# A change to a kernel

A Trainium2 kernel in Tile. Each change is traced through the code before it is run; then its result is given, and at the end why.

## The inputs

From the reference program:

~~~python
kernel_name = 'mk_gnn_preln_d1_gnn_r16_673c24'
~~~

The reference program's inputs, by name, type and shape:

~~~text
x: float32 [1024, 512]
src: int32 [16384]
dst: int32 [16384]
L0_gnn_cond: float32 [16, 256, 512]
L0_gnn_bn_w: float32 [512]
L0_gnn_bn_b: float32 [512]
L0_gnn_gcn_in_w: float32 [512, 512]
L0_gnn_gcn_in_b: float32 [512]
L0_gnn_gcn_out_w: float32 [512, 512]
L0_gnn_gcn_out_b: float32 [512]
L0_gnn_Wq: float32 [4, 512, 512]
L0_gnn_Wk: float32 [4, 512, 512]
L0_gnn_Wv: float32 [4, 512, 512]
L0_gnn_Wo: float32 [4, 512, 512]
L0_gnn_ln2_w: float32 [4, 512]
L0_gnn_ln2_b: float32 [4, 512]
L0_gnn_ln3_w: float32 [4, 512]
L0_gnn_ln3_b: float32 [4, 512]
L0_gnn_geglu_w: float32 [4, 512, 4096]
L0_gnn_geglu_b: float32 [4, 4096]
L0_gnn_ffo_w: float32 [4, 2048, 512]
L0_gnn_ffo_b: float32 [4, 512]
~~~

## The kernel

This version passes the check below. Parts that the changes do not touch are left out, as marked.

~~~python
from contextlib import ExitStack, contextmanager, nullcontext
from itertools import islice
import concourse.bass as bass
import concourse.tile as tile
from concourse import mybir
from concourse.masks import make_identity
from concourse._compat import with_exitstack
F32 = mybir.dt.float32
F16 = mybir.dt.float16
BF16 = mybir.dt.bfloat16
F32R = mybir.dt.float32r
I32 = mybir.dt.int32
# ... lines 13 to 16 left out
P = 128
# ... lines 18 to 49 left out
):
    nc = tc.nc
    pin = tc.keep_in_program_order
# ... lines 53 to 55 left out
    L = Wq.shape[0]
# ... lines 57 to 59 left out
    NB = N // P
    KC = D // P
    HP = H // 2
    ET = E // P
    NPG = N // BS
    NG = NB
    R = DFF // D
    MB = M // P
    assert (D, DC, DH, NPG) == (512, 512, 64, 64) and M == 256
    const = ctx.enter_context(tc.tile_pool(name="const", bufs=1))
    slots = ctx.enter_context(tc.tile_pool(name="slots", bufs=35))
    work = ctx.enter_context(tc.tile_pool(name="work", bufs=10))
    hpool = ctx.enter_context(tc.tile_pool(name="hpool", bufs=1))
    rows = ctx.enter_context(tc.tile_pool(name="rows", bufs=1))
    small = ctx.enter_context(tc.tile_pool(name="small", bufs=4))
    dram = ctx.enter_context(tc.tile_pool(name="dram", bufs=1, space=bass.MemoryType.DRAM))
    psum = ctx.enter_context(tc.tile_pool(name="psum", bufs=8, space=bass.MemoryType.PSUM))
# ... lines 77 to 86 left out
    def in_order(engine):
        traced = nc.cur_bb.bb.instructions
        n = len(traced)
        before = next((i for i in reversed(traced) if i.engine == engine), None)
        yield
        for i in traced[n:]:
            if i.engine == engine:
                if before is not None:
                    tc.add_manual_dep(i, before.name, mybir.DependencyInfo(
                        mybir.DependencyClass.NoSync, mybir.DependencyReason.DATA))
                before = i
    @contextmanager
    def behind_traced(*engines):
        traced = nc.cur_bb.bb.instructions
        n = len(traced)
        last = {e: next(i for i in reversed(traced) if i.engine == e) for e in engines}
# ... lines 103 to 107 left out
    def expect_none(label):
        with behind_traced(mybir.EngineType.PE):
            tc.mark_branch_hint_location(label, "LikelyTaken", [mybir.EngineType.PE])
    def bank(name):
        return psum.tile([P, 512], F32, tag="bank", name=name)
    def t512(name, dtype=F32):
        return work.tile([P, 512], dtype, tag="t512", name=name)
    def slot(name):
        return slots.tile([P, 2, 512], F32, tag="slot", name=name)
    def slots_of(n, name):
        return [slot(f"{name}_{i}") for i in range(n)]
# ... lines 119 to 126 left out
    def share(wide):
        shared.close()
        pool = shared.enter_context(tc.tile_pool(name="shared", bufs=2 if wide else 3))
        share.columns, share.pool = 3 * D // 2 if wide else D, pool
    def three_halves(name):
        return share.pool.tile([P, share.columns], F32, tag="gs2", name=name)
    def load_row(vec, offset, name):
        t = three_halves(name)[:, :D]
# ... lines 135 to 178 left out
    def scaled(xts, mv, rstd, name, to=None):
        xns = []
        for i, xt in enumerate(xts):
            xn = to[i] if to else t512(f"xn_{name}_{i}")
            scaled.last = nc.vector.tensor_scalar(xn, xt, mv[:, 2 * i:2 * i + 1],
                                                  rstd[:, i:i + 1], OP.subtract, OP.mult)
            xns.append(xn)
        return xns
# ... lines 187 to 206 left out
    LN2W, LN2B, LN3W, LN3B = (i * L * KC for i in range(4))
# ... lines 208 to 212 left out
    cond_dram = dram.tile([NG, 3, 2, P, 1024], F32, name="cond_dram")
# ... lines 214 to 216 left out
    def turn_cond(g, by=(0, 1), each=lambda ins: ins):
        t = slots_of(2, f"ct_0_{g}")
        for i, ctile in enumerate(raw_conds.pop(g)):
            pt = four(transposed(ctile, f"cond_{g}_{i}", each))
            for k in range(2):
                to, of = t[k][:, :, i * P:(i + 1) * P], pt[:, 2 * k:2 * k + 2, :]
                if by[k]:
                    nc.vector.tensor_copy(to, of)
                else:
                    nc.scalar.copy(to, of)
# ... lines 227 to 236 left out
        of = cond[2 * g:2 * g + 2].rearrange("a m c -> (a m) c").bitcast(U16)
# ... lines 238 to 244 left out
    def join_cond(g):
        t = slots_of(2, f"ct_0_{g}")
        for k, of in enumerate(raw_conds.pop(g)):
# ... lines 248 to 251 left out
            else:
                nc.scalar.copy(to, planes)
        raw_x[0, g] = t
    def fetch_cond(g):
        if g in BY_QUEUE:
            raw_conds[g] = [t512(f"cq_{g}_{k}") for k in range(KC)]
# ... lines 258 to 260 left out
        elif g < NG:
            raw_conds[g] = [t512(f"cond_{g}_{i}") for i in range(2 * MB)]
# ... lines 263 to 272 left out
    def load_parts(l, g):
        if g < NG:
# ... lines 275 to 281 left out
    def left_parts(x, name, t=None, between=None, third_behind=None):
        parts = [slots_of(len(x), f"{n}_{name}") for n in ("ah", "al", "as")]
        for h, l, s, x in zip(*parts, x):
# ... lines 285 to 289 left out
            if t:
                with tc.issue_after(third_behind.ins) if third_behind else nullcontext():
# ... lines 292 to 313 left out
    def right_flow(x, name, to):
        h, l, s = (slot(f"{n}_{name}") for n in ("bh", "bl", "bs"))
# ... lines 316 to 324 left out
    def split_cond(g, behind=None):
        if g < NG:
            conds[g] = [[], [], []]
            for i, x in enumerate(raw_x.pop((0, g))):
                with tc.issue_after(behind.ins) if behind and i else nullcontext():
# ... lines 330 to 335 left out
    def plain(to, left, c, right, of=range(KC)):
# ... lines 337 to 339 left out
    class Twelve:
        def __init__(self, name, left, c, right, to, by):
            self.name, self.left, self.c, self.right = name, left, c, right
            self.to, self.by = to, by
        def multiply(self, which, start, stop):
            left, right = self.left[which], self.right[which]
            for k in range(KC):
                pin(nc.tensor.matmul(self.bank,
# ... lines 348 to 352 left out
        def begin(self):
# ... lines 354 to 357 left out
        def end(self):
            self.multiply(2, False, True)
            if self.by:
                nc.vector.tensor_copy(self.to(), self.bank)
            else:
                nc.scalar.copy(self.to(), self.bank)
    def staggered(units, beside):
        for i, u in enumerate(units):
            u.begin()
# ... lines 367 to 379 left out
    def keys(l, g, wk, n=0, by=(0, 1)):
        to = blocks_in(kTs, g, f"kT_{l}_{g}")
        return [Twelve(f"k_{l}_{g}_{c}", wk, c, conds[g], to(c), by[c % 2]) for c in range(n, KC)]
    def values(l, g, wv, n=0, by=(0, 1)):
        to = blocks_in(vs, g, f"v_{l}_{g}")
        return [Twelve(f"v_{l}_{g}_{c}", conds[g], c, wv, to(c), by[c % 2])
# ... lines 386 to 388 left out
    gp = graph.enter_context(tc.tile_pool(name="graph", bufs=1))
# ... lines 390 to 394 left out
    for nb in range(NB):
# ... lines 396 to 401 left out
    ids_f = slot("ids_f").rearrange("p a b -> p (a b)")
# ... lines 403 to 409 left out
    at = 0
    for vec in (ln2_w, ln2_b, ln3_w, ln3_b):
        nc.gpsimd.dma_start(prow[at:at + L * KC, :], vec.rearrange("l (k p) -> (l k) p", p=P))
        at += L * KC
    for vec in (bn_w, bn_b):
        nc.gpsimd.dma_start(prow[at:at + KC, :], vec.rearrange("(k p) -> k p", p=P))
        at += KC
# ... lines 417 to 463 left out
    nc.scalar.copy(edges_t, pe[:, :2 * P].rearrange("p (a b) -> p a b", a=2))
# ... lines 465 to 471 left out
    ids_made = nc.scalar.copy(ids, ids_f)
    (_, load_act, load_pe, load_dve, _), (unsorted,) = nc.values_load_multi_w_load_instructions(total_out, min_val=0,
                                                                   max_val=2 * P)
# ... lines 475 to 498 left out
    for nb, xn in enumerate(scaled(xb, mean, root, "x", xb)):
# ... lines 500 to 510 left out
    nc.scalar.copy(cols, pc[:, :n_cols])
    nc.scalar.copy(gcols, pg[:, :P])
# ... lines 513 to 551 left out
        for _ in project_steps(*args):
# ... lines 553 to 563 left out
    sums = slot("sums")
# ... lines 565 to 580 left out
    acc, counted = {}, {}
# ... lines 582 to 584 left out
    def count(t):
# ... lines 586 to 591 left out
        for j in touched(t):
# ... lines 593 to 605 left out
            if done:
                nc.scalar.copy(counts[j // 2][:, :, j % 2 * HALF:(j % 2 + 1) * HALF], to)
                counted[j] = t
        for j, when in list(counted.items()):
            if t - when >= 8:
                if j % 2:
                    degrees(j // 2, C[j // 2], t512(f"part_{j // 2}"))
                    save_counts(j // 2)
                del counted[j]
    def count_any():
# ... lines 616 to 620 left out
        to, key, keys_of = hall[:, 0, :ET], hall[:, 0, ET:2 * ET], hall[:, 0, 2 * ET:4 * ET]
# ... lines 622 to 626 left out
        for pair in range(NB // 2):
            for q in range(2):
                d, of = 2 * pair + q, keys_of[:, q * ET:(q + 1) * ET]
# ... lines 630 to 642 left out
            for q in range(2):
                d = 2 * pair + q
                for i in range(2):
                    nc.scalar.copy(whole[q][:, i, :], banks[2 * q + i])
# ... lines 647 to 649 left out
                nc.scalar.copy(C[d].bitcast(F32R), whole[q])
# ... lines 651 to 669 left out
    steps = (step for nb in range(NB)
             for step in project_steps(nb, h0T, w_in, "in",
                                       lambda nb, ph: nc.scalar.copy(hs_in[nb], ph)))
    turn_cond(1, (0, 0))
    begun = {n: slots_of(2, f"{n}_begun") for n in ("k0", "v0", "k1")}
    def begin(n, c, left, right):
        a = bank(f"begun_{n}_{c}")
        plain(a, left, c, right)
        nc.scalar.copy(begun[n][c // 2][:, c % 2, :], a)
    with tc.issue_after(shifted_last.ins):
        for c in range(2):
            begin("k0", c, raw_wk, raw_x[0, 0])
    with ExitStack() as behind:
        for begun_by in (scaled_last, shifted_last):
            behind.enter_context(tc.issue_after(begun_by.ins))
        for t in range(ET):
            if t % (ET // (NB * KC)) == 0:
                next(steps)
            count(t)
            if t % 10 == 4 and t // 10 < EARLY:
                turn_by_queue(t // 10, t512)
            if t == ET - 6:
                expect_none("stray")
        for _ in steps:
# ... lines 694 to 697 left out
        begin("k1", 0, raw_wk, raw_x[0, 1])
        first_v = bank("begun_v0")
        with tc.issue_after(load_dve.ins):
            for j in counted:
                if j % 2:
                    degrees(j // 2, C[j // 2], t512(f"part_{j // 2}"))
# ... lines 704 to 706 left out
        value_last = next(i for i in reversed(nc.cur_bb.bb.instructions)
                          if i.engine == mybir.EngineType.PE)
    last = small.tile([P, NB], F32, tag=f"rs_y{NB}", name="last_deg", bufs=4)[:, :1]
    nc.vector.tensor_copy(last, pdeg[:, NB - 1:NB])
    with tc.If(unsorted > 0, label="stray"):
        count_any()
        first = next(i for i in nc.cur_bb.bb.instructions if i.engine == mybir.EngineType.PE)
# ... lines 714 to 746 left out
                        nc.tensor.matmul(pas[d // 4][k][:, c0:c0 + P],
                                         part[s][:, k * P:(k + 1) * P], by_sources(left)[:, s, :],
                                         start=False, stop=False, skip_group_check=True)
    graph.close()
    parts_pool = graph.enter_context(tc.tile_pool(name="parts", bufs=NB))
    high_rows = [parts_pool.tile([P, 512], F32, tag="high", name=f"high_{nb}") for nb in range(NB)]
    parts_in = of_twelve_bits(high_rows), of_twelve_bits(rows_of("hs_low"))
    for nb in range(NB):
        own, hi = hs_in[nb], high_rows[nb]
        nc.scalar.mul(parts_in[0][nb], own, root[:, nb:nb + 1])
        nc.vector.scalar_tensor_tensor(parts_in[1][nb], own, root[:, nb:nb + 1], hi, OP.mult,
                                       OP.subtract)
        if nb == 0:
            nc.scalar.copy(begun["v0"][0][:, 0, :], first_v)
            rsqrt(last, "deg_last", to=root[:, NB - 1:NB])
    def into_h(d, pa):
        nc.vector.scalar_tensor_tensor(h[d], pa, root[:, d:d + 1], h[d], OP.mult, OP.add)
    def acc_tile(name):
        return accs.tile([P, 512], F32, tag="acc", name=name)
    def turn(xn, to_halves, c0, wcol, bcol, name, by=(0, 1), each=lambda ins: ins):
        pt = transposed(xn, name, each)
        for k in range(KC):
            to = to_halves[k // 2][:, k % 2, c0:c0 + P]
            of = pt[:, k * P:(k + 1) * P]
            w, b = cols[:, wcol + k:wcol + k + 1], cols[:, bcol + k:bcol + k + 1]
            if by[k % 2]:
                nc.vector.tensor_scalar(to, of, w, b, OP.mult, OP.add)
            else:
                nc.scalar.activation(to, of, AF.Identity, bias=b, scale=w)
    def planes_of(t):
# ... lines 777 to 784 stand in the diff
        planes = xn.bitcast(U16).rearrange("p (w k n) -> p w k n", w=2, n=P)
        for i, to in enumerate(to_halves):
            words = to.bitcast(U16)[:, :, 2 * c0:2 * (c0 + P)]
            copy(words.rearrange("p k (n w) -> p w k n", w=2), planes[:, :, 2 * i:2 * i + 2, :])
    def scale_columns(to_halves, wcol, bcol, by=(0, 1), at=slice(0, 4 * P)):
        for k in range(KC):
            to = to_halves[k // 2][:, k % 2, at]
            w, b = cols[:, wcol + k:wcol + k + 1], cols[:, bcol + k:bcol + k + 1]
            if by[k % 2]:
                nc.vector.tensor_scalar(to, to, w, b, OP.mult, OP.add)
            else:
                nc.scalar.activation(to, to, AF.Identity, bias=b, scale=w)
    class Across:
        def __init__(self, t, name):
            self.t, self.name, self.turned = t, name, None
        def send(self):
            self.turned, self.t = self.t, t512(f"pT_{self.name}")
            send_across(self.turned, self.t)
        def land(self):
            if self.turned is not None:
                nc.vector.tensor_copy(words_of(self.t), planes_of(self.turned))
    def scores(l, g, qT, kT, between=None):
        c0 = (g % 4) * P
        probs = {}
        banks = [bank(f"sc_{l}_{g}_{u}") for u in range(4)]
        for c2 in range(2):
            for a in range(2):
                for j in range(2):
                    pj = slice(j * DH, (j + 1) * DH)
                    for b in range(2):
                        pin(nc.tensor.matmul(
# ... lines 816 to 827 left out
        def soften(u):
            ps3 = banks[u].rearrange("p (a m) -> p a m", a=2)
            pr = t512(f"pr_{l}_{g}_{u}")
# ... lines 831 to 842 left out
        with in_order(mybir.EngineType.Activation):
# ... lines 844 to 850 left out
    def mix(l, g, probs, v, hooks, each=pin, by=(0, 1)):
        po = bank(f"po_{l}_{g}")
        def weigh(c2, pTs):
            for a in range(2):
                c = 2 * c2 + a
                for b in range(2):
                    for m in range(MB):
                        for j in range(2):
                            n0 = c * P + b * NPG
                            at = (a * MB + m) * P + b * NPG
                            each(nc.tensor.matmul(
                                po[j * DH:(j + 1) * DH, n0:n0 + NPG],
                                v[b][:, m, c * P + j * DH:c * P + (j + 1) * DH],
                                pTs[j][:, at:at + NPG],
                                start=(m == 0), stop=(m == MB - 1)))
        turned = [], []
        for u in range(4):
            pT = probs[u].t
            if probs[u].turned is None:
                pt, pT = transposed(pT, f"pr_{l}_{g}_{u}", each), t512(f"pT_{l}_{g}_{u}")
                if by[u % 2]:
                    nc.vector.tensor_copy(pT, pt)
                else:
                    nc.scalar.copy(pT, pt)
# ... lines 875 to 879 left out
        parts = high, low, third = [t512(f"o{n}_{l}_{g}") for n in "hls"]
# ... lines 881 to 888 left out
        for which, to in enumerate((y, y, x)):
# ... lines 890 to 899 left out
    def out_parts(l, wo):
        high = four_wide(f"oh_{l}")
        low = slots_of(2, f"ol_{l}")
        third = [acc_tile(f"os_{l}_{c}") for c in range(HP)]
# ... lines 904 to 919 left out
    def stage(x, to, name):
        t = three_halves(f"gs2_{name}")
# ... lines 922 to 927 left out
    def staged(l):
        def columns(c, n):
            return geglu_w[l][2 * n * P:2 * (n + 1) * P, c:c + M if c % DFF == 0 else c + P]
        def fetch(j):
            if j < 2:
                tiles = [acc_tile(f"gp_{l}_{j}_{n}") for n in range(2)]
# ... lines 934 to 936 left out
            else:
                tiles = [acc_tile(f"gx_{l}_{j}_{k}") for k in range(2)]
# ... lines 939 to 978 left out
    class HalfWeights:
# ... lines 980 to 982 left out
        def load(self, j):
            parts = slots_of(3, f"gp_{self.l}_{j}")
            for i, t in enumerate(parts):
                self.last = nc.sync.dma_start(self.tall(t),
                                              half_dram[j, :, :, i].rearrange("n p f -> p n f"))
            self.parts[j] = [self.tall(t) for t in parts]
        def tall(self, t):
            return flat(t).rearrange("p (k f) -> p k f", k=KC)
    class Half(Twelve):
        def __init__(self, name, left, c, right, emit):
            self.name, self.left, self.c, self.right, self.emit = name, left, c, right, emit
        def multiply(self, which, start, stop):
            for k in range(KC):
                right = self.right[k // 2][which]
                pin(nc.tensor.matmul(self.bank,
# ... lines 998 to 1005 left out
    def halves(l, half, weights, right, f):
        def of_column(c):
            cv = l * 2 * DFF // P + c
            gate = t512(f"gg_{l}_{half}_{c}")
# ... lines 1010 to 1017 left out
            return [Half(f"g{j}_{l}_{half}_{c}", weights.parts[j], c, right, emit)
# ... lines 1019 to 1024 left out
    def right_beside(name, x, h, s):
        low = slot(f"gl_{name}")
        nc.scalar.mul(h.bitcast(F32R), x, INWARD / TINY)
        less = [t512(f"gt_{name}_{k}") for k in range(2)]
        for k in range(2):
            nc.scalar.mul(less[k], h[:, k, :], TINY)
        for k in range(2):
            yield low
            pin(nc.vector.scalar_tensor_tensor(low.bitcast(F32R)[:, k, :], x[:, k, :], 1.0 / TINY,
                                               h[:, k, :], OP.mult, OP.subtract))
            pin(nc.gpsimd.tensor_tensor(s.bitcast(F32R)[:, k, :], low[:, k, :], less[k],
                                        OP.subtract))
    def split_left(x, h, l, s, t):
        yield pin(nc.scalar.mul(h.bitcast(F32R), x, INWARD * TINY))
        split_left.low = pin(nc.vector.scalar_tensor_tensor(l.bitcast(F32R), h, -1.0 / TINY, x,
                                                            OP.mult, OP.add))
        yield split_left.low
        for at in range(0, x.shape[-1], 512):
            h_at, l_at, s_at = (t[:, at:min(at + 512, x.shape[-1])] for t in (h, l, s.bitcast(F32R)))
            split_left.last = pin(t.tensor_tensor(s_at, h_at, l_at, OP.subtract))
# ... lines 1045 to 1047 left out
    class Chunk:
        def __init__(self, l, r, c):
            self.n, self.c = f"{l}_{r}_{c}", c
            self.cv = l * 2 * DFF // P + r * KC + c
            self.x = [flat(slot(f"gxa_{self.n}")), t512(f"gxb_{self.n}")]
# ... lines 1053 to 1060 left out
        def sums(self):
            a, b, last = (columns_of(x) for x in self.x)
            for to, x, y, op in ((a[:, 3], a[:, 2], b[:, 1], OP.add),
# ... lines 1064 to 1066 left out
                pin(nc.gpsimd.tensor_tensor(to, x, y, op))
        def split_steps(self, low, t):
            if low:
                last = three_halves(f"gs2_{self.n}")
                all_to = [[t512(f"g{n}b_{self.n}") for n in "hls"],
                          [last[:, i * M:(i + 1) * M] for i in range(3)]]
            else:
                all_to = [[flat(slot(f"g{n}a_{self.n}")) for n in "hls"]]
# ... lines 1075 to 1078 left out
            for flow in flows:
                next(flow)
            yield
            while flows:
                flow = flows.pop(0)
                if next(flow, None):
# ... lines 1085 to 1089 left out
        def multiply(self, i, which, to, start, stop):
            for k in range(2):
                pin(nc.tensor.matmul(to, self.part(i, which)[:, k, :],
# ... lines 1093 to 1095 left out
        def begin(self, i):
# ... lines 1097 to 1100 left out
        def scale(self, i):
            to = self.begin(i)
            pin(nc.scalar.mul(to, to, 1.0 + TINY))
        def scale_onto(self, i, term):
            to = self.banks.get(i)
            if to is None:
                to = self.begin(i)
            pin(nc.vector.scalar_tensor_tensor(to, to, 1.0 + TINY, term, OP.mult, OP.add))
# ... lines 1109 to 1112 left out
        def gate(self, to, of):
            cg = self.cv + DFF // P
            pin(nc.scalar.activation(to, of, AF.Gelu, bias=gcols[:, cg:cg + 1]))
# ... lines 1116 to 1118 left out
        def end_first(self):
            self.s1 = acc_tile(f"gs1_{self.n}")
            pin(nc.scalar.copy(self.s1, self.end(0)))
        def steps(self, sum_next, begun=False):
            n, bias = self.n, gcols[:, self.cv:self.cv + 1]
            def add(to, x, y):
                pin(nc.vector.tensor_tensor(to, x, y, OP.add))
# ... lines 1126 to 1133 left out
            u2, u3 = (acc_tile(f"g{x}_{n}") for x in ("u2", "u3"))
# ... lines 1135 to 1142 left out
            g1 = acc_tile(f"g1_{n}")
            if begun:
                self.begin(2)
# ... lines 1146 to 1153 left out
            g0 = acc_tile(f"g0_{n}")
# ... lines 1155 to 1158 left out
            pin(nc.vector.scalar_tensor_tensor(f0, a, bias, g0, OP.add, OP.mult))
            yield
            pin(nc.vector.scalar_tensor_tensor(f1, d, bias, g1, OP.add, OP.mult))
            self.f.store(self.c)
    class StagedChunk(Chunk):
        def __init__(self, l, c):
# ... lines 1165 to 1167 left out
            for i, t in enumerate(long):
                nc.sync.dma_start(self.blocks(flat(t)), self.home(slice(0, 4), i))
# ... lines 1170 to 1174 left out
        def load_rest(self):
            short = [t512(f"gb{i}_{self.n}") for i in range(3)]
            for i, t in enumerate(short):
                nc.sync.dma_start(self.blocks(t), self.home(slice(4, 6), i))
            end = three_halves(f"gs2_{self.n}")[:, :3 * M]
# ... lines 1180 to 1182 left out
    class Gated:
        def __init__(self, l, r):
            self.n, self.r, self.tiles = f"{l}_{r}", r, []
        def of(self, c):
            if c == len(self.tiles):
                self.tiles.append(slot(f"fT_{self.n}_{c}"))
# ... lines 1189 to 1193 left out
    class Output:
        def __init__(self, l):
            self.l, self.raw, self.f, self.raw_w, self.w, self.banks = l, {}, {}, {}, {}, {}
        def fetch(self, n):
            if n < 2 * UNITS:
                s, u = divmod(n, UNITS)
                self.raw[n] = slot(f"fr_{self.l}_{n}")
# ... lines 1201 to 1204 left out
        def fetch_w(self, u):
            if u < UNITS:
                self.raw_w[u] = slot(f"wff_{self.l}_{u}")
                nc.sync.dma_start(self.raw_w[u], ffo_w[self.l][2 * u * P:2 * (u + 1) * P, :].rearrange(
                    "(k p) f -> p k f", p=P))
        def split_w(self, u):
            x, name = self.raw_w.pop(u), f"wff_{self.l}_{u}"
            h, l, s = self.w[u] = [slot(f"{n}_{name}") for n in ("bh", "bl", "bs")]
            pin(nc.scalar.mul(twelve_bits(h), x, INWARD / TINY))
            yield
            for k in range(2):
                pin(nc.vector.scalar_tensor_tensor(
# ... lines 1217 to 1219 left out
                pin(nc.vector.scalar_tensor_tensor(
# ... lines 1221 to 1225 left out
        def products(self, n):
            s, u = divmod(n, UNITS)
            left, right = self.f.pop(n), self.w[u]
            for b in range(4):
# ... lines 1230 to 1232 left out
                for which, to in enumerate((y, y, x)):
                    if which:
                        yield
                    for k in range(2):
                        pin(nc.tensor.matmul(
# ... lines 1238 to 1245 left out
    class Rows:
        def __init__(self, l, half, x):
            self.x, self.n, self.parts = x, f"ln2_{l}_{half}", [[], [], []]
        def high(self, i):
            for n, part in zip("hls", self.parts):
                part.append(slot(f"b{n}_{self.n}_{i}"))
# ... lines 1252 to 1262 left out
    class QueryWeights:
# ... lines 1264 to 1269 left out
        def rest(self, i):
            for n, part in zip("ls", self.parts[1:]):
                part.append(slot(f"a{n}_wq_{self.l}_{i}"))
# ... lines 1273 to 1277 left out
    def queries(l, half, wq, rows, by):
        to = blocks_in(qTs, half, f"qT_{l}_{half}")
        return [Twelve(f"q_{l}_{half}_{c}", wq.parts, c, rows.parts, to(c), by[c % 2])
                for c in range(KC)]
    qTs = {}
    xns, wq = {}, None
# ... lines 1284 to 1293 left out
    def scale_first(half, root):
        blocks = range(4 * half, 4 * half + 4)
        xns.update(zip(blocks, scaled([h[nb] for nb in blocks], mv_first[half], root,
                                      f"ln2_0_{4 * half}")))
        scale_first.last = scaled.last
    def scaled_by_act(blocks, mv, root, name):
# ... lines 1300 to 1303 left out
        def scale(*which, to=None):
            for i in which or range(n):
                nb = blocks[i]
                xns[nb] = to[i] if to else t512(f"xn_{name}_{nb}")
                nc.scalar.activation(xns[nb], h[nb], AF.Identity, bias=less[:, i:i + 1],
# ... lines 1309 to 1321 left out
    def turn_first(l, blocks, by=((0, 1),)):
        for i, nb in enumerate(blocks):
            xn, c0 = xns.pop(nb), nb % 4 * P
            turn(xn, lnT[nb // 4], c0, LN2W + l * KC, LN2B + l * KC, f"ln2_{l}_{nb}",
                 by[i % len(by)], pin)
# ... lines 1327 to 1332 left out
    accs = ctx.enter_context(tc.tile_pool(name="accs", bufs=6))
    wos = ctx.enter_context(tc.tile_pool(name="wos", bufs=1))
    for n in range(EARLY, len(BY_QUEUE) * KC):
        turn_by_queue(n, acc_tile)
# ... lines 1337 to 1340 left out
    def load_counts():
        again = [t.bitcast(F32R).rearrange("p a b -> p (a b)") for t in slots_of(NB, "ce")]
        for to, of in zip(again, c_dram):
            nc.gpsimd.dma_start(to, of.rearrange("p d n -> p (d n)"))
        nc.sync.dma_start(dinv_dram.rearrange("n p -> p n"), dinv)
        row = [t512(f"dinv_{half}") for half in range(2)]
# ... lines 1347 to 1351 left out
    def load_base():
        pairs = slots_of(NB // 2, "base")
        for i, pair in enumerate(pairs):
            nc.sync.dma_start(pair, base_dram[2 * i:2 * i + 2].rearrange("n p d -> p n d"))
# ... lines 1356 to 1365 left out
    class RowsInTurn(dict):
        def __init__(self, name):
            self.name = name
        def take(self, nb):
            pair = slot(f"{self.name}_{nb // 2}")
            for i in range(2):
                self[nb // 2 * 2 + i] = pair[:, i, :]
# ... lines 1373 to 1382 left out
    for l in range(L):
# ... lines 1384 to 1386 left out
        if l:
            units = keys(l, 0, wk, by=(0, 0)) + values(l, 0, wv, by=(0, 0))
            units[0].to()
        else:
            root = deviations(mv_first[1], "ln2_0_4")
            for i in range(2):
                wq.high(i)
                with waiting_for(rsqrt.last, mybir.EngineType.Pool):
# ... lines 1395 to 1408 left out
        def join_some(copy, *blocks):
            for nb in blocks:
                join(xns.pop(nb), lnT[nb // 4], nb % 4 * P, copy)
        def join_first():
# ... lines 1413 to 1415 left out
            join_some(nc.scalar.copy, 0)
            norm_more()
        def scale_more(*which):
            to_scale[0](*which, to={i: acc_tile(f"xn_ln2_{l}_{half[1][i]}") for i in which})
        def send_more():
            for nb in half[1]:
                send_across(xns[nb], t512(f"pl_ln2_{l}_{nb}"))
        def join_more():
            lnT.append(slots_of(2, f"ln2T_{l}_1"))
            join_some(nc.scalar.copy, 4)
        def scale_turned(half):
            scale_columns(lnT[half], LN2W + l * KC, LN2B + l * KC)
# ... lines 1428 to 1440 left out
        if l:
            with in_order(mybir.EngineType.Activation), in_order(mybir.EngineType.DVE):
                staggered(units, {
                    0: join_first,
                    1: lambda: (join_some(nc.scalar.copy, 1),
# ... lines 1446 to 1452 left out
                staggered_queries(0, first_rows, {
                    0: lambda: (join_some(nc.scalar.copy, 5),
# ... lines 1455 to 1459 left out
        else:
            with in_order(mybir.EngineType.Activation), in_order(mybir.EngineType.DVE):
# ... lines 1462 to 1479 left out
        ln3T, ln3S, right = [], [], {}
        def take_ln3():
            ln3T.extend(slots_of(2, f"ln3T_{l}_{i}") for i in range(len(ln3T), 2))
            ln3S.extend(slots_of(3, f"ln3S_{l}"))
            right.update(zip((5, 6, 4, 3), (ln3S[1], ln3T[1][0], ln3S[0], ln3S[2])))
        def ln3_norm(*blocks, behind=None):
            with tc.issue_after(behind.ins) if behind else nullcontext():
                if blocks:
                    of = [h[nb] for nb in blocks]
                    name = f"ln3_{l}_{blocks[0]}"
                    xns.update(zip(blocks, scaled(of, *moments(of, name), name)))
        def ln3_turn(nb, by=(0, 1), each=lambda ins: ins):
            turn(xns.pop(nb), ln3T[nb // 4], nb % 4 * P, LN3W + l * KC, LN3B + l * KC,
                 f"ln3_{l}_{nb}", by, each)
        def ln3_sums(t, *blocks, third=nc.gpsimd):
            at = slice(blocks[0] % 4 * P, (blocks[-1] % 4 + 1) * P)
            b11, b12, b21, b22 = (ln3T[i][k][:, :, at] for k in range(2) for i in range(2))
            s0, s1, s2 = (x[:, :, at] for x in ln3S)
# ... lines 1498 to 1500 left out
        def ln3_last_sum(t, *blocks):
            at = slice(blocks[0] % 4 * P, (blocks[-1] % 4 + 1) * P)
            b12, b22 = (ln3T[1][k][:, :, at] for k in range(2))
# ... lines 1504 to 1508 left out
        fetched = {}
        def fetch_x(nb):
            if not fetched:
                with waiting_for(scores.last, mybir.EngineType.SP):
                    fetched["bias"] = load_row(gcn_out_b, 0, "bias_out")
            fetched[nb] = acc_tile(f"x_again_{nb}") if len(fetched) < 3 else three_halves(f"x_again_{nb}")
            nc.sync.dma_start(fetched[nb], x[nb * P:(nb + 1) * P, :])
        def base_of(nb):
            xt, bias_out, xn = fetched.pop(nb), fetched["bias"], t512(f"again_{nb}")
            nc.scalar.activation(xn, xt, AF.Relu, bias=x_shift[:, nb:nb + 1],
                                 scale=x_root[:, nb:nb + 1])
            nc.vector.tensor_tensor(xt, xt, bias_out, OP.add)
            nc.vector.tensor_tensor(xt, xt, xn, OP.add)
            nc.sync.dma_start(base_dram[nb], xt)
        ffb = []
        share(False)
        def add_bias(t, *blocks):
            if not ffb:
                with waiting_for(scores.last, mybir.EngineType.SP):
                    ffb.append(load_row(ffo_b, l * D, f"ffb_{l}"))
            for nb in blocks:
                t.tensor_tensor(h[nb], h[nb], ffb[0], OP.add)
        mv_kept = mv_first[0]
        def scale_kept():
            root = deviations(mv_kept, f"ln3_{l}_0")
            return scaled_by_act(range(4), mv_kept, root, f"ln3_{l}")
        kept_steps = []
        def turn_kept():
            scale = scale_kept()
            yield
# ... lines 1539 to 1548 stand in the diff
                next(kept_steps[0])
        def join_kept(*blocks, copy=nc.vector.tensor_copy):
            if not ln3T:
                ln3T.append(slots_of(2, f"ln3T_{l}_0"))
            for nb in blocks:
                join(xns.pop(nb), ln3T[nb // 4], nb % 4 * P, copy)
        def ln3_norm_by_act(*blocks):
            name = f"ln3_{l}_{blocks[0]}"
            mv, root = moments([h[nb] for nb in blocks], name)
            scale = scaled_by_act(blocks, mv, root, name)
            return lambda: scale(to=[acc_tile(f"xn_{name}_{nb}") for nb in blocks])
        def nothing():
            pass
        ends = []
        staging = staged(l)
        items = dict(EARLY_ITEMS if l == 0 else LATE_ITEMS)
        def stage_some(*place):
            with behind_traced(mybir.EngineType.DVE, mybir.EngineType.Activation):
                for _ in range(items.pop(place, 0)):
                    next(staging)
        for g in range(NG - 2):
            if not g:
                probs = scores(l, g, qT, kTs.pop(g))
                for u in range(4 if l else 2):
                    probs[u].send()
            wo_flow = out_parts(l, wo) if not g else iter(())
            wo = next(wo_flow, wo)
            for nb in BASES.get((l, g), ()):
                fetch_x(nb)
            k = keys(l, g + 1, wk, 1 if l == 0 and g == 0 else 0)
            for i, u in enumerate(k):
                u.begin()
                if not i:
                    for end in ends:
                        end()
                if i > 1:
                    k[i - 2].end()
                if i < 3:
                    probs[i].land()
# ... lines 1588 to 1594 stand in the diff
            k[-2].end()
            if l == g == 0:
                next(wo_flow)
            else:
                for _ in wo_flow:
                    pass
            if l:
                load_parts(l, g + 2)
            v = values(l, g + 1, wv)
            oT = mix(l, g, probs, vs.pop(g), (k[-1].end, v[0].begin), by=(0, 0 if l == g == 0 else 1))
            if l == g == 0:
                next(wo_flow)
            probs = scores(l, g + 1, qT, kTs.pop(g + 1), v[1].begin)
            if l == g == 0:
                with tc.issue_after(scores.second.ins):
                    for _ in wo_flow:
                        pass
            with tc.issue_after(scores.last.ins):
                oT = oT()
            for nb in BASES.get((l, g), ()):
                with tc.issue_after(scores.last.ins), \
                        waiting_for(scores.last, mybir.EngineType.Activation):
                    base_of(nb)
            if l == 0:
                fetch_cond(g + 3)
# ... lines 1620 to 1639 stand in the diff
            v[2].end()
# ... lines 1641 to 1654 stand in the diff
            if g == NG - 3:
                add_bias(nc.vector, *range(4))
        assert not items and next(staging, None) is None
        g = NG - 2
        last = l == L - 1
        f_first = Gated(l, 0)
        Chunk.rights = {}
        chunks = [(r, c) for r in range(1, R) for c in range(KC)]
        ready = []
        def load():
            if chunks:
                ready.append(Chunk(l, *chunks.pop(0)))
        def sum_chunk(n):
            if n < len(ready):
                ready[n].sums()
        def begin_split(n, low, t=nc.gpsimd):
            flow = ready[n].split_steps(low, t) if n < len(ready) else iter(())
            next(flow, None)
            return flow
        rights = {}
        def split_right(i, x, at=None, pool=False):
            if i not in rights:
                rights[i] = slots_of(3, f"gr_{l}_{i}")
            h, low, third = rights[i]
            pieces = [slice(0, 2)] if at else [slice(0, 1), slice(1, 2)]
            at = at or slice(0, 512)
            nc.scalar.mul(twelve_bits(h)[:, :, at], x[:, :, at], INWARD / TINY)
            for k in pieces:
                nc.vector.scalar_tensor_tensor(twelve_bits(low)[:, k, at], x[:, k, at], 1.0 / TINY,
                                               h[:, k, at], OP.mult, OP.subtract)
            yield
            for k in pieces:
                if pool:
                    more = t512(f"gt_{l}_{i}_{k.start}")[:, None, :]
                    nc.scalar.mul(more, h[:, k, at], TINY)
                    nc.gpsimd.tensor_tensor(twelve_bits(third)[:, k, at], low[:, k, at], more,
                                            OP.subtract)
                else:
                    nc.vector.scalar_tensor_tensor(twelve_bits(third)[:, k, at], h[:, k, at], -TINY,
                                                   low[:, k, at], OP.mult, OP.add)
        def split_early(i):
            for _ in split_right(i, ln3T[0][i]):
                pass
        def send_turned(normalise):
            normalise()
            for nb in (NG - 4, NG - 3):
                with tc.issue_after(weights.last.ins):
                    send_across(xns[nb], t512(f"pl_ln3_{l}_{nb}"))
            next(early, None)
        def split_late(at):
            flows = [split_right(i, x, at) for i, x in late]
            for _ in range(2):
                for flow in flows:
                    next(flow, None)
        take_ln3()
        weights = HalfWeights(l)
        with in_order(mybir.EngineType.DVE):
            k = keys(l, g + 1, wk, by=(0, 0))
# ... lines 1713 to 1764 stand in the diff
        g = NG - 1
        lnT = None
        Chunk.rights.update(rights)
        late = (7, ln3T[1][0]), (2, ln3T[1][1])
        half_0 = halves(l, 0, weights, [rights[i] for i in (0, 1)], f_first)
        half_1 = halves(l, 1, weights, [rights.setdefault(i, slots_of(3, f"gr_{l}_{i}"))
                                        for i, block in late], f_first)
        with in_order(mybir.EngineType.DVE):
# ... lines 1773 to 1780 stand in the diff
                add_bias(nc.vector, g - 3, g - 2)
# ... lines 1782 to 1793 stand in the diff
            for _ in attn_out(l, g, oT, wo, pin):
                pass
            moments_into(mv_last[:, 2:], [h[g]], f"ln3_{l}_{g}")
            xns.update(zip((g - 1, g), scaled([h[g - 1], h[g]], mv_last,
                                              deviations(mv_last, f"ln3_{l}_{g}"), f"ln3_{l}_{g}")))
            units[1].begin()
            units[0].end()
            ln3_sums(nc.vector, g - 3, g - 2)
            share(True)
            ffb.clear()
            with tc.issue_after(scores.last.ins):
                ffb.append(load_row(ffo_b, l * D, f"ffb_again_{l}"))
            ready[0].load_rest()
            units[2].begin()
            units[1].end()
            units[3].begin()
            ln3_turn(g - 1, (1, 1), pin)
            ln3_turn(g, (0, 0), pin)
            split_late(slice(2 * P, 4 * P))
            units[2].end()
            ready[0].begin_first()
            units[3].end()
            ready[0].begin(1)
            ln3_sums(nc.vector, g - 1, g, third=nc.vector)
            ln3_last_sum(nc.gpsimd, g - 3, g - 2)
            ln3_last_sum(nc.gpsimd, g - 1, g)
        Chunk.rights[2] = rights[2]
        def right_alone(name, x, h, s):
            low = slot(f"gl_{name}")
            for k in range(2):
                nc.scalar.mul(h.bitcast(F32R)[:, k, :], x[:, k, :], INWARD / TINY)
            for k in range(2):
                yield low
                pin(nc.vector.scalar_tensor_tensor(low.bitcast(F32R)[:, k, :], x[:, k, :], 1.0 / TINY,
                                                   h[:, k, :], OP.mult, OP.subtract))
                pin(nc.vector.scalar_tensor_tensor(s.bitcast(F32R)[:, k, :], h[:, k, :], -TINY,
                                                   low[:, k, :], OP.mult, OP.add))
        def late_parts():
            for i in LATE:
# ... lines 1833 to 1836 left out
                else:
                    high, mid = slot(f"gr_{name}"), slot(f"gs_{name}")
                flow = (right_alone if i in ALONE else right_beside)(name, x, high, mid)
                Chunk.rights[i] = high, next(flow), mid
# ... lines 1841 to 1844 left out
        def fill(n=1):
            for _ in range(n):
                next(parts, None)
        units = half_1(0) + half_1(1)
        units[0].begin()
        ready[0].end_first()
        fill(3)
        units[1].begin()
        units[0].end()
        with behind_traced(mybir.EngineType.Activation):
            fill(3)
        ready.append(StagedChunk(l, PLAIN + 1))
        units[2].begin()
        units[1].end()
        fill(1)
        units[3].begin()
        units[2].end()
        first_flow = ready[0].steps(lambda: None, True)
        for _ in range(2):
            next(first_flow)
        units[3].end()
        fill(1)
        load()
        def split_rest(short, behind=None):
            long = begin_split(0, False)
            next(long, None)
            with waiting_for(behind or split_left.low, mybir.EngineType.Pool):
# ... lines 1872 to 1876 left out
        before, short = None, iter(())
        for r in range(R):
            f = Gated(l, r) if r else f_first
            for c in range(0 if r else PLAIN, KC):
# ... lines 1881 to 1890 left out
                if before:
                    next(flow)
                if 0 < n < 8:
                    next(ahead)
                for _ in islice(short, 2):
                    pass
                if before:
                    next(flow)
                the_last = (r, c) == (R - 1, KC - 1)
                if before and r:
                    if not the_last:
                        split_rest(short)
                    load()
                for _ in parts:
                    pass
                if the_last:
                    with in_order(mybir.EngineType.Activation), in_order(mybir.EngineType.DVE), \
                            in_order(mybir.EngineType.Pool):
                        output.split(0, nc.gpsimd, lambda: split_rest(short, left_parts.low))
                    output.fetch(1)
                for step in range(3):
                    if before:
                        next(before, None)
                    next(flow)
                    if before and not r and step == 0:
                        split_rest(short)
                        load()
                    if step == 2 and not before:
                        with in_order(mybir.EngineType.DVE):
                            add_bias(nc.vector, NG - 2, NG - 1)
                    if step == 1 and not before:
                        ready[0].load_rest()
                        sum_chunk(1)
                        load()
# ... lines 1925 to 1929 left out
                if n == 0:
                    next(ahead)
        output.fetch_w(2)
        next(before)
        first_unit = output.products(0)
        for _ in range(2):
            next(first_unit)
        for _ in before:
# ... lines 1938 to 1956 left out
        else:
# ... lines 1958 to 1971 left out
            def send_first():
                for nb in half[0]:
                    send_across(xns[nb], t512(f"pl_ln2_{l + 1}_{nb}"))
# ... lines 1975 to 1984 left out
        with in_order(mybir.EngineType.DVE):
            for n in range(2 * UNITS):
# ... lines 1987 to 1989 left out
                for _ in range(5):
                    next(ahead, None)
                for _ in output.products(n) if n else first_unit:
                    pass
                beside.get(n, nothing)()
            if not last:
# ... lines 1996 to 1999 left out
                next(more_wv)
    shared.close()
    for nb in range(4, 8):
# ... lines 2003 to 2012 left out
    with tc.If(unsorted > 0, label="left"):
        add_left_turned(slot("left_out"), hs_out, pas)
# ... lines 2015 to 2025 left out
    for nb in range(NB):
        of, at = turned[nb // 4], slice(nb % 4 * P, (nb % 4 + 1) * P)
        y, x = bank(f"py_{nb}"), bank(f"px_{nb}")
        for which, to in enumerate((y, y, x)):
            for k in range(KC):
                nc.tensor.matmul(to, twelve_bits(of[which][k // 2])[:, k % 2, at],
# ... lines 2032 to 2068 left out
~~~

## The check

Each version is built for the chip and then run in the instruction-level simulator with its race detector on. The run must end, and the outputs must be finite and agree with the reference within bounds. A version can fail by a data race, a semaphore race, a deadlock, NaN or inf, wrong values, a read of memory that it has not written, or a refusal by the build. The simulator fills memory that was never written with NaN and refuses most reads of bytes that still belong to an earlier tile. Tile gives a tile its slot at its first write; tiles of one tag take their slots in the order in which the code first writes them, while other ready work may be reordered; a deadlock over slots is found when the kernel is built.

## Change 1, to the kernel above

~~~diff
--- before.py
+++ after.py
@@ -777,8 +777,8 @@
         return t.bitcast(U16).rearrange("p (w c) -> p w c", w=2)
     def words_of(t):
         return t.bitcast(U16).rearrange("p (c w) -> p w c", w=2)
-    def send_across(t, by):
-        nc.vector.tensor_copy(planes_of(by), words_of(t))
+    def send_across(t, by, copy=nc.vector.tensor_copy):
+        copy(planes_of(by), words_of(t))
         nc.sync.dma_start(planes_of(t).rearrange("p w (k n) -> p (w k) n", n=P), by.bitcast(U16),
                           transpose=True)
     def join(xn, to_halves, c0, copy=nc.vector.tensor_copy):
@@ -1539,10 +1539,16 @@
             to = {}
             for nb in range(5):
                 if nb < 4:
-                    to[nb] = (three_halves if nb > 1 else acc_tile)(f"xn_ln3_{l}_{nb}")
+                    if l:
+                        to[nb] = (three_halves if nb > 1 else acc_tile)(f"xn_ln3_{l}_{nb}")
+                    else:
+                        if nb % 2 == 0:
+                            pair = slot(f"xn_ln3_{l}_{nb}")
+                        to[nb] = pair[:, nb % 2, :]
                     scale(nb, to=to)
                 if nb:
-                    send_across(xns[nb - 1], t512(f"pl_ln3_{l}_{nb - 1}"))
+                    send_across(xns[nb - 1], t512(f"pl_ln3_{l}_{nb - 1}"),
+                                nc.vector.tensor_copy if l else nc.scalar.copy)
                 yield
         def next_kept():
             with behind_traced(mybir.EngineType.DVE, mybir.EngineType.Activation):
@@ -1588,7 +1594,7 @@
                     if i == 2:
                         probs[3].land()
                 stage_some(g, "k", i)
-                if l and g == NG - 3 and i:
+                if g == NG - 3 and i:
                     next_kept()
                 if l or g or i:
                     next(wo_flow, None)
@@ -1620,20 +1626,20 @@
                 split_cond(g + 2, None if g else scores.last)
             v[0].end()
             stage_some(g, "v")
-            if l and g == NG - 3:
+            if g == NG - 3:
                 next_kept()
             v[2].begin()
             v[1].end()
             pieces = attn_out(l, g, oT, wo, pin)
             next(pieces)
-            n = {3: 0, 4 if l else 5: 2}.get(g)
+            n = {3: 0, 4: 2}.get(g)
             if n is not None:
                 moments_into(mv_kept[:, 2 * n:2 * n + 4], [h[n], h[n + 1]], f"ln3_{l}_{n}")
             def send(*which):
                 for u in which:
                     probs[u].send()
             v[3].begin()
-            if l and g == NG - 3:
+            if g == NG - 3:
                 next_kept()
             send(0, 1)
             next(pieces)
@@ -1641,14 +1647,11 @@
             next(pieces, None)
             send(2, 3)
             ends = [v[3].end]
-            if l and g == NG - 4:
+            if g == NG - 4:
                 kept_steps.append(turn_kept())
                 next_kept()
-            if g == NG - 3:
-                if l:
-                    join_kept(0, 1)
-                else:
-                    scale_kept()()
+            if l and g == NG - 3:
+                join_kept(0, 1)
             if l == 0 and g + 3 < NG:
                 join_cond(g + 3)
             stage_some(g, "end")
@@ -1713,52 +1716,39 @@
             k[0].begin()
             for end in ends:
                 end()
-            if l:
-                join_kept(2, copy=nc.scalar.copy)
-            else:
-                ln3_turn(0, (1, 1), pin)
-                ln3_turn(1, (0, 0), pin)
+            if not l:
+                join_kept(0)
+            join_kept(2 if l else 1, copy=nc.scalar.copy)
             k[1].begin()
             for u in range(4):
                 probs[u].land()
-            if l:
-                join_kept(3, copy=nc.scalar.copy)
-                scale_columns(ln3T[0], LN3W + l * KC, LN3B + l * KC)
-            else:
-                ln3_turn(2, (1, 1), pin)
-                ln3_turn(3, (0, 0), pin)
+            if not l:
+                join_kept(2, copy=nc.scalar.copy)
+            join_kept(3, copy=nc.scalar.copy)
+            scale_columns(ln3T[0], LN3W + l * KC, LN3B + l * KC)
             k[2].begin()
             k[0].end()
-            normalise = (ln3_norm_by_act if l else ln3_norm)(g - 2, g - 1)
+            normalise = ln3_norm_by_act(g - 2, g - 1)
             k[3].begin()
             k[1].end()
             k[2].end()
             v = values(l, g + 1, wv, by=(0, 0))
             act_order = ExitStack()
-            if l:
-                act_order.enter_context(in_order(mybir.EngineType.Activation))
-                early = split_right(0, ln3T[0][0])
-                next(early)
-                for j in (1, 0):
-                    weights.load(j)
+            act_order.enter_context(in_order(mybir.EngineType.Activation))
+            early = split_right(0, ln3T[0][0])
+            next(early)
+            for j in (1, 0):
+                weights.load(j)
             oT = mix(l, g, probs, vs.pop(g), (
-                k[-1].end, lambda: send_turned(normalise) if l else split_early(0), v[0].begin))
-            if not l:
-                weights.load(1)
+                k[-1].end, lambda: send_turned(normalise), v[0].begin))
             probs = scores(l, g + 1, qT, kTs.pop(g + 1), v[1].begin)
             for u in range(2):
                 probs[u].send()
             oT = oT()
-            if not l:
-                weights.load(0)
             split_early(1)
             v[0].end()
-            if not l:
-                ln3_turn(g - 2, (1, 1), pin)
             v[2].begin()
             v[1].end()
-            if not l:
-                ln3_turn(g - 1, (0, 0), pin)
             v[3].begin()
             v[2].end()
             act_order.close()
@@ -1773,8 +1763,7 @@
             units = half_0(0) + half_0(1)
             before = oT
             def attn_before():
-                if l:
-                    join_kept(NG - 4, NG - 3, copy=nc.scalar.copy)
+                join_kept(NG - 4, NG - 3, copy=nc.scalar.copy)
                 for _ in attn_out(l, g - 1, before, wo, pin):
                     pass
                 moments_into(mv_last[:, :2], [h[g - 1]], f"ln3_{l}_{g - 1}")
@@ -1782,12 +1771,11 @@
             mv_last = small.tile([P, 4], F32, tag="mv2", name=f"mv_last_{l}", bufs=2)
             for u in range(2):
                 probs[u].land()
-            with in_order(mybir.EngineType.Activation) if l else nullcontext():
+            with in_order(mybir.EngineType.Activation):
                 oT = mix(l, g, probs, vs[g], (v[3].end, attn_before))
                 vs.pop(g)
                 oT = oT()
-                if l:
-                    scale_columns(ln3T[1], LN3W + l * KC, LN3B + l * KC, at=slice(0, 2 * P))
+                scale_columns(ln3T[1], LN3W + l * KC, LN3B + l * KC, at=slice(0, 2 * P))
                 split_late(slice(0, 2 * P))
                 units[0].begin()
             ready.append(StagedChunk(l, PLAIN))
~~~

### Trace

1. Hunks in order.
- `send_across` gains a `copy` argument.
- `turn_kept` at l=0 writes into halves of a "slot" pair (two new slots) instead of acc/"gs2" tiles, and sends with `nc.scalar.copy`.
- The `next_kept` guards lose `l`, and n=2 moves from g=5 to g=4 at l=0.
- At g=NG-4 `turn_kept` starts in every layer. The l=0 `scale_kept()()` goes, and `join_kept(0, 1)` at g=5 stays for l>0 only.
- At g=NG-2, l=0 joins blocks 0..3 and scales columns instead of `ln3_turn`. `ln3_norm_by_act`, `split_right(0)`, weight loads before `mix`, and `send_turned` become common.
- At g=NG-1, `join_kept(4, 5)`, the ACT order and `scale_columns` become common.

2. Generator count. `range(4)`, `NG - 4` with n=4 and halves of 4 blocks fit NG=8. `turn_kept` yields once after `scale_kept()`, then for nb=0..4, so six times. The calls are one at g=4; i=1,2,3 at g=5; one after `v[0].end()`; one after `v[3].begin()`. That is six. The last trip sends block 3, so all four sends are traced before g=6.

3. Are the statistics written before `scale_kept()` at g=4? `{3: 0, 4: 2}` gives `mv_kept[:, 0:4]` from h[0],h[1] at g=3 and `[:, 4:8]` from h[2],h[3] at g=4. Both stand above `kept_steps.append(turn_kept())`. h[3] is finished by `attn_out` of g=3, so the values are final.

4. Is h changed before it is normalised? `add_bias(nc.vector, *range(4))` stands at the end of g=5. `scale(nb)` for nb=0..3 is traced at i=1,2,3 and after `v[0].end()`, all earlier, and the tile dependency orders the read before the write. For blocks 4 and 5, `normalise()` runs inside `mix` of g=6, while `add_bias(nc.vector, g - 3, g - 2)` is in g=7.

5. Does `pair` have a value at odd nb? `if nb % 2 == 0: pair = slot(...)` sets it at nb=0 and nb=2, and it persists in the generator frame. The half is [P, 512] fp32, 2048 bytes, contiguous. `planes_of` splits it as U16 into 2 x 512 columns, and the DMA destination is [P, 8, 128]. The second half starts at 2048, which is 32-byte aligned; the data are 2-byte and the partitions 128, issued from SP, so the transpose constraints in the Trainium skill hold.

6. Is a U16 copy on ScalarE exact? Compute is fp32 internally, and U16 values below 65536 are exact there. The joins of l=1 already use `nc.scalar.copy` on such planes. Operands are SBUF on both sides.

7. The order copy, transpose, join: the DMA reads `by` and overwrites `xns[nb]`, after the copy that read it. These are tile dependencies for which semaphores are generated. Two halves of one pair are disjoint bytes, and a shared tile can only add waits. Transposes stay on `nc.sync`, so no second transposing stream arises from the changed lines; the queue of `turn_by_queue` is left out.

8. ln3T at l=0: `take_ln3()` precedes the joins, so `range(len(ln3T), 2)` makes both halves there. `join_kept` then finds `ln3T` non-empty and skips its own append. Blocks 0..3 write all 512 columns of `ln3T[0]` before `scale_columns(ln3T[0], ...)`, which precedes `split_right(0, ln3T[0][0])`. Nothing reads unwritten bytes.

9. ln3T[1]: `join_kept(NG - 4, NG - 3)` in `attn_before` writes columns 0..255, `scale_columns(..., at=slice(0, 2 * P))` follows, then `split_late(slice(0, 2 * P))`. Blocks 6 and 7 come through `ln3_turn`, then `split_late(slice(2 * P, 4 * P))`. The scaling touches only the first 256 columns, so blocks 6 and 7 are not scaled twice.

10. Names: `early` is made before `send_turned` runs inside `mix`. `weights.last` is set by `load(1)` and `load(0)` beforehand. Both were l>0 only and are now common, so no removed block leaves a name undefined. `split_early(1)` still fills `rights[1]`, and `rights[0]` is filled by `early`: its first `next` does high and low, its second the third part, driven in `send_turned`.

11. Can slots deadlock at l=0? At g=5 near `split_cond(7)`, a count from visible lines: conds[6] 6, conds[7] 6, raw_x 2, wk 6, wv 6, wo low 2, kT and v of g=6 about 4, q about 2, the pairs 2. That is 36 at worst against 35. kT of g=6 is consumed by `scores(l, g + 1, ...)`, already traced, so 2 come back: 34. The bodies of `blocks_in` and the other holders are left out, so the total cannot be formed exactly.

12. Would a waiting slot close a cycle? The pairs are released by joins in g=6, which need `ln3T[0]` (2 slots) and the transposes already sent. By then conds[6] and raw_x are finished with, returning 8. In g=6 the six weight slots and three of `rights[0]` come after the pairs are gone and wk is spent, which is the arrangement l=1 lives with. No cycle appears in printed lines; the margin is narrow.

13. acc tiles: `out_parts` holds HP third parts (4 if H=8), leaving 2 of 6 for `xn_ln3_0_4_4` and `xn_ln3_0_4_5`, released by the joins in g=7. Any x fetches at l=0 would also use acc, but `base_of` stores them within g≤5. That explains why pairs, not acc tiles, serve blocks 0..3.

14. ACT order in g=7: `attn_before` joins on ACT inside the ordered region need the transposes of `send_turned`. Those DMAs stand behind weight loads whose staging is complete by the assert above, and wk's slots are free once `k[-1].end` has run, so the wait resolves.

15. Weighing: data flow, step counts and operand rules close. The riskiest new access is the pair halves at l=0, closed for values by the six-call count and `join_kept` of all four blocks. The remaining doubt is a slot deadlock through unseen holders. The forecast is a pass.

Verdict before the run: it passes the check (chance of passing: 77 in 100).

### Result

The version passed the check.

## Why change 1 passed

A near version deadlocked:

~~~text
DeadlockException: Deadlock detected!
Tile xn_ln3_0_2_7780 (needed by I-7781, InstActivation from kernel.py::1308) is waiting for a slot of tag 'acc' of pool 'accs' (bufs=6); all of that tag's slots are held by os_0_0_6091, os_0_1_6092, os_0_2_6093, os_0_3_6094, xn_ln3_0_0_7719, xn_ln3_0_1_7740.
If the tiles on a line above must be live at the same time, raise bufs= for their tag or give some of them another tag.
  line 2048, in kernel: with _tile.TileContext(nc) as tc:
~~~

From that version to this one:

~~~diff
--- before.py
+++ after.py
@@ -1540,5 +1540,10 @@
             for nb in range(5):
                 if nb < 4:
-                    to[nb] = (three_halves if l and nb > 1 else acc_tile)(f"xn_ln3_{l}_{nb}")
+                    if l:
+                        to[nb] = (three_halves if nb > 1 else acc_tile)(f"xn_ln3_{l}_{nb}")
+                    else:
+                        if nb % 2 == 0:
+                            pair = slot(f"xn_ln3_{l}_{nb}")
+                        to[nb] = pair[:, nb % 2, :]
                     scale(nb, to=to)
                 if nb:
~~~

The riskiest place is where block outputs for layer 0 live between `scale(nb, to=to)` at g = NG-3 and their joins at g = NG-2. "accs" has `bufs=6`. In layer 0 the four third parts of `out_parts`, allocated by `acc_tile(f"os_{l}_{c}")`, stay live because later `attn_out(l, g, oT, wo, pin)` calls still use `wo`; two slots remain.

The near version drew all four outputs from "acc". Its message names os_0_0 to os_0_3, xn_ln3_0_0 and xn_ln3_0_1 as the six holders, with xn_ln3_0_2 waiting. Block 0 gives its slot back only after `join_kept(0)`, which is traced in the next round; the last uses of `wo` are traced one round later still, at g = NG-1. The message does not print the order edges that close the cycle; likely they are the pinned and `behind_traced` ones.

Here `pair = slot(f"xn_ln3_{l}_{nb}")` with `to[nb] = pair[:, nb % 2, :]` puts four [P, 512] outputs into two "slot" tiles, and "accs" keeps its two free slots. Blocks NG-4 and NG-3 take acc tiles later, through `ln3_norm_by_act`, after the joins of blocks 0 to 3 in code order.

The deciding rule, that a tile waits until a slot of its tag is released, comes from the message and the stated slot behaviour. That 35 "slot" tiles suffice is shown by the run.

On a chip. No chip run of this version is shown, and a pass in the simulator leaves that open.

The trace in hindsight. The forecast was right. Step 13 decided it: four os tiles leave two of six, hence pairs.

Step 10's "Both were l>0 only" is false of the weight loads: the old code ran `weights.load(1)` and `weights.load(0)` at l = 0 too, after `mix` and after `oT = oT()`; only `early` and `send_turned` were l>0 only. Step 12's "wk is spent" is false in code order: both loads precede `mix`, whose hook `k[-1].end` still multiplies from `wk`.

Steps 11 and 12 rest on left-out holders: the addends do sum to 36, then 34, but the total is a guess. Step 13's "within g≤5" holds for the printed calls whatever the unprinted `BASES` contains, since `fetch_x` and `base_of` are both called inside `for g in range(NG - 2)`. The pass settles the slot doubt for this build.

To carry over. When a path reserved for later layers is opened to the first, list which tiles of its pool tag are still held there and where each is released, before reusing the same tag.
